# A change to a kernel

A Trainium2 kernel in Tile. Each change is traced through the code before it is run; then its result is given, and at the end why.

## The inputs

From the reference program:

~~~python
kernel_name = 'mk_gnn_preln_d1_gnn_r8_bad59f'
def setup_inputs(seed: int=0):
    np.random.seed(seed)
    _w = jnp.asarray
    def _rec_inputs():
        import jax
        import jax.numpy as jnp
        _gk = jax.random.key(seed)
        x = -0.0003713 + 1 * jax.random.normal(jax.random.fold_in(_gk, 1), (12500, 256), jnp.float32)
        src = jax.random.randint(jax.random.fold_in(_gk, 2), (200000,), 0, 12500, jnp.int32)
        dst = jnp.minimum((12500 * jax.random.uniform(jax.random.fold_in(_gk, 3), (200000,)) ** 2.0).astype(jnp.int32), 99999)
        _o = jnp.argsort(dst, stable=True)
        src = src[_o]
        dst = dst[_o]
        return (x, src, dst)
    x, src, dst = _rec_inputs()
    def _L0_gnn_setup():
        import jax, jax.numpy as jnp
        import numpy as np
        N, HID, HEADS = (6250, 256, 8)
        D = HID // HEADS
        E = 100000
        def _gnn_layer(x, edge_index, Wq, bq, Wk, bk, Wv, bv, Wskip, bskip, gamma, beta):
            n = x.shape[0]
            src, dst = (edge_index[0], edge_index[1])
            q = (x @ Wq + bq).reshape(n, HEADS, D)
            k = (x @ Wk + bk).reshape(n, HEADS, D)
            v = (x @ Wv + bv).reshape(n, HEADS, D)
            logits = jnp.einsum('ehd,ehd->eh', q[dst], k[src]) / jnp.sqrt(jnp.float32(D))
            seg_max = jax.ops.segment_max(logits, dst, num_segments=n)
            expv = jnp.exp(logits - seg_max[dst])
            denom = jax.ops.segment_sum(expv, dst, num_segments=n)
            attn = expv / denom[dst]
            agg = jax.ops.segment_sum(attn[:, :, None] * v[src], dst, num_segments=n)
            out = agg.reshape(n, HID) + (x @ Wskip + bskip)
            h = jax.nn.gelu(out, approximate=False)
            y = x + h
            mu = jnp.mean(y, axis=-1, keepdims=True)
            var = jnp.var(y, axis=-1, keepdims=True)
            return (y - mu) / jnp.sqrt(var + 1e-05) * gamma + beta
        key = jax.random.key(seed)
        ks = jax.random.split(key, 12)
        s = 0.02
        x = jax.random.normal(ks[0], (N, HID), dtype=jnp.float32)
        edge_index = jax.random.randint(ks[1], (2, E), 0, N, dtype=jnp.int64)
        Wq = jax.random.normal(ks[2], (HID, HID), dtype=jnp.float32) * s
        bq = jnp.zeros((HID,), dtype=jnp.float32)
        Wk = jax.random.normal(ks[3], (HID, HID), dtype=jnp.float32) * s
        bk = jnp.zeros((HID,), dtype=jnp.float32)
        Wv = jax.random.normal(ks[4], (HID, HID), dtype=jnp.float32) * s
        bv = jnp.zeros((HID,), dtype=jnp.float32)
        Wskip = jax.random.normal(ks[5], (HID, HID), dtype=jnp.float32) * s
        bskip = jnp.zeros((HID,), dtype=jnp.float32)
        gamma = jnp.ones((HID,), dtype=jnp.float32)
        beta = jnp.zeros((HID,), dtype=jnp.float32)
        return {'x': x, 'edge_index': edge_index, 'Wq': Wq, 'bq': bq, 'Wk': Wk, 'bk': bk, 'Wv': Wv, 'bv': bv, 'Wskip': Wskip, 'bskip': bskip, 'gamma': gamma, 'beta': beta}
    _L0_gnn_all = _L0_gnn_setup()
    _L0_gnn_in = {k: v for k, v in _L0_gnn_all.items() if k in ('Wq', 'bq', 'Wk', 'bk', 'Wv', 'bv', 'Wskip', 'bskip', 'gamma', 'beta')}
    del _L0_gnn_all
    return {'x': x, 'src': src, 'dst': dst, 'L0_gnn_Wq': _L0_gnn_in['Wq'], 'L0_gnn_bq': _L0_gnn_in['bq'], 'L0_gnn_Wk': _L0_gnn_in['Wk'], 'L0_gnn_bk': _L0_gnn_in['bk'], 'L0_gnn_Wv': _L0_gnn_in['Wv'], 'L0_gnn_bv': _L0_gnn_in['bv'], 'L0_gnn_Wskip': _L0_gnn_in['Wskip'], 'L0_gnn_bskip': _L0_gnn_in['bskip'], 'L0_gnn_gamma': _L0_gnn_in['gamma'], 'L0_gnn_beta': _L0_gnn_in['beta']}
~~~

## The kernel

This version passes the check below. Parts that the changes do not touch are left out, as marked.

~~~python
import bisect
import math
from contextlib import ExitStack
import concourse.bass as bass
import concourse.tile as tile
from concourse import mybir
from concourse._compat import with_exitstack
# ... lines 8 to 13 stand in the diff
AF = mybir.ActivationFunctionType
OP = mybir.AluOpType
# ... lines 16 to 21 left out
PSUM = bass.MemoryType.PSUM
DRAM = bass.MemoryType.DRAM
P = 128
HEADS = 8
BIG = 1.0e38
OFF = 1 << 20
EPS = 1e-5
S = 8
K = 3
CH = K * P
WN = 64
NARROW = {0: 0, 2: 32, 1: 64, 3: 96}
WNN = 32
USED = {WNN: 30, WN: 60}
FIN_FIRST, WALKED = 15, 47
HALF = P // 2
SURE = 51
DENSE = 16
SKIP = 6128
FIRST = 72
RUNS = (16, 7, 6, 5, 5, 4, 4, 4, 4, 3, 3, 3, 3, 3, 3, 3)
ROUNDS = ((0, 4), (4, 8), (8, 12), (12, 16))
# ... lines 44 to 49 stand in the diff
NOWHERE = 96.0
IN_RANGE = "every node's number in the tables made on the chip is clamped to the list of nodes"
@with_exitstack
def gnn_kernel(ctx: ExitStack, tc: tile.TileContext, x, src, dst, Wq, bq, Wk, bk, Wv, bv,
               Wskip, bskip, gamma, beta, out):
    nc = tc.nc
    N, HID = x.shape
    E = src.shape[0]
# ... lines 58 to 60 left out
    KV = 2 * HID
    NBLK = N // P + 1
    NP = NBLK * P
    NB = next(n for n in (7, 6, 5, 4, 3, 2, 1) if NBLK % n == 0)
    assert HID % P == 0 and NP + P <= OFF and NBLK <= P and N > P
    dram = ctx.enter_context(tc.tile_pool(name="dram", bufs=1, space=DRAM))
# ... lines 67 to 72 stand in the diff
    w_q = consts.tile([P, KC, HID], F32, name="w_q")
    one_row = consts.tile([3, P], BF16, name="one_row")
    b_q3 = consts.tile([3, HID], BF16, name="b_q3")
# ... lines 76 to 82 stand in the diff
        return nc.sync.dma_start(t, w.rearrange("(c p) n -> p c n", p=P))
    def rows(t, a, queue=nc.scalar):
        return queue.dma_start(t, bass.AP(tensor=a.tensor, offset=a.offset,
                                          ap=[[0, t.shape[0]], [1, HID]]))
    def pieces(b3, b, scale):
        with tc.tile_pool(name="pcs", bufs=1) as pool:
            left = pool.tile([3, 3, HID], F32, name="left")
            t = pool.tile([3, 3, HID], BF16, name="piece")
            own = pool.tile([3, 3], F32, name="piece_of")
            nc.gpsimd.iota(own, pattern=[[-1, 3]], base=0, channel_multiplier=1,
# ... lines 93 to 113 left out
        ps = psum.tile([P, KC, P], F32, name="ps_t")
# ... lines 115 to 118 left out
    def norm_stats(pool, t, mean, rstd):
        n = t.shape[1]
        st = pool.tile([P, n, 6], F32, name="st")
        mv = pool.tile([P, n, 2], F32, name="mv")
# ... lines 123 to 128 left out
    def project(plan, check):
# ... lines 130 to 134 left out
        group = [g for g, n in enumerate(sizes) for _ in range(n)]
        def aside(zero, biases):
            nc.gpsimd.dma_start(h_tab[NP:, :], zero)
            rows(gam, gamma, nc.gpsimd)
# ... lines 139 to 145 stand in the diff
            for _ in range(LATER):
                yield 1
            yield from make_near(tc, near, near_n)
        with tc.tile_pool(name="proj_c", bufs=1) as cpool, \
                tc.tile_pool(name="proj", bufs=2) as pool, \
                tc.tile_pool(name="proj_ps", bufs=2, space=PSUM) as psum:
            def load():
                g = len(x_in)
# ... lines 154 to 156 left out
                xt = pool.tile([P, 4, HID], F32, name="x_in", bufs=5)[:, :n, :]
# ... lines 158 to 167 left out
            def measure(i):
                g = group[i]
                b, n = i - starts[g], sizes[g]
                if b == 0:
                    st = pool.tile([P, 4, 6], F32, name="st", bufs=3)
                    mv = pool.tile([P, 4, 2], F32, name="mv", bufs=4)[:, :n, :]
# ... lines 174 to 183 left out
            def scales(g):
                _, mv, nr, sd = at[g]
                nc.vector.reciprocal(nr[:, :, 1], sd)
                nc.vector.scalar_tensor_tensor(nr[:, :, 0], mv[:, :, 0], -1.0, nr[:, :, 1],
                                               op0=OP.mult, op1=OP.mult)
            def normalise(i):
# ... lines 190 to 194 left out
                nc.scalar.activation(h_of[g][:, b, :], x_in[g][:, b, :], AF.Relu,
                                     scale=nr[:, b, 1:2], bias=nr[:, b, 0:1])
# ... lines 197 to 202 stand in the diff
                ps = psum.tile([P, KC, P], F32, name="ps_t")
                h = h_of[group[i]][:, i - starts[group[i]], :]
                for c in range(KC):
                    nc.tensor.transpose(ps[:, c, :], h[:, c * P:(c + 1) * P], ident)
                hT = pool.tile([P, KC, P], F32, name="hT", bufs=4)
                nc.scalar.copy(hT, ps)
                return hT
            x_in, at, h_of, turned = [], {}, {}, {}
# ... lines 211 to 216 stand in the diff
            for t, w in ((w_kv[:, :, :HID], Wk), (w_kv[:, :, HID:], Wv)):
# ... lines 218 to 224 stand in the diff
                nc.tensor.transpose(warm[:, 0, :], ident, ident)
            measured = summed = counted = scaled = normalised = ahead = 0
            rooted, waiting, full, ends = [], [], [], [a + n for a, n in zip(starts, sizes)]
            filler, rest = aside(zero, biases), 0
            def stats(g):
# ... lines 230 to 258 left out
            for i in range(NBLK):
# ... lines 260 to 294 left out
                nc.vector.tensor_tensor(kvo[:, b, :], ps_kv, b_kv, op=OP.add)
                if b == n - 1:
# ... lines 297 to 303 stand in the diff
                        normal_to(4)
                        turn_to(3)
                    if i == 1:
                        stats(3)
# ... lines 308 to 311 left out
                    if i == 3:
                        stats(4)
# ... lines 314 to 320 left out
                if rest == 0:
                    rest = next(plan, NBLK)
# ... lines 323 to 327 left out
    def queries(q_tab):
        with tc.tile_pool(name="qry", bufs=2) as pool, \
                tc.tile_pool(name="qry_ps", bufs=2, space=PSUM) as psum:
# ... lines 331 to 358 left out
        rstd = pool.tile([P, n], F32, name="rstd2")
# ... lines 360 to 369 left out
    NST = next(n for n in range(K, P)
               if S * ((n - 1) * (CH - 1) + KL * P - 1) >= E - SKIP + ROOM)
# ... lines 372 to 375 left out
    pl = ctx.enter_context(tc.tile_pool(name="plan", bufs=1))
# ... lines 377 to 379 left out
    own = pl.tile([P, KC, HEADS], F32, name="own_heads")
# ... lines 381 to 384 left out
    pen_tab = dram.tile([NST, 2, S, CH + 1], BF16, name="pen_tab")
    run_tab = dram.tile([P, SIDE * sum(RUNS) + P], F32, name="run_tab")
    cnt_tab = dram.tile([P, NBLK, DENSE], I16, name="cnt_tab")
    with tc.tile_pool(name="pln", bufs=1) as pool, tc.tile_pool(name="pln_e", bufs=1) as ep, \
            tc.tile_pool(name="pln_ps", bufs=1, space=PSUM) as psum:
        with tc.manual_schedule():
            project(*make_plan(tc, pool, ep, psum, src, dst, N, HOLDS, NST, NT, dram, ident,
                               flag, idx, d0_row, slot_row, e_tab, pen_tab, run_tab, own))
    fits = nc.values_load(flag[0:1, 0:1], min_val=0, max_val=1)
    many = nc.values_load(flag[0:1, 2:3], min_val=0, max_val=1)
# ... lines 395 to 402 stand in the diff
        queries(q_tab)
        walk_partitions(tc, src, dst, N, NP, HID, ident, flag, q_tab, kv_tab, gtab, dram)
        with tc.tile_pool(name="gfin", bufs=2) as pool, \
                tc.tile_pool(name="gfin_c", bufs=1) as cpool, \
                tc.tile_pool(name="gfin_ps", bufs=2, space=PSUM) as psum:
            b_s = cpool.tile([P, HID], F32, name="b_s")
            bet = cpool.tile([P, HID], F32, name="bet")
            for t, a in ((b_s, bskip), (bet, beta)):
# ... lines 411 to 437 left out
    return bass.AP(tensor=a.tensor, offset=a.offset + first + n - 1, ap=[a.ap[0], [-1, n]])
def fetch_edges(nc, t, a, E, C):
    full, rest = divmod(E, C)
# ... lines 441 to 474 left out
    nc.gpsimd.dma_start(hd_d, bass.AP(tensor=dst.tensor, offset=dst.offset + SKIP + HOLDS - SPARE - 1,
                                      ap=[[HOLDS, S - 1], [1, SPARE + 2]]))
# ... lines 477 to 494 left out
    nc.gpsimd.iota(own, pattern=[[-P // D, own.shape[1]], [1, HEADS]], base=0,
                   channel_multiplier=0, allow_small_or_imprecise_dtypes=True)
# ... lines 497 to 499 left out
    step = pool.tile([NST, 1], F32, name="step")
    nc.gpsimd.iota(step, pattern=[[0, 1]], base=0, channel_multiplier=STEP,
                   allow_small_or_imprecise_dtypes=True)
    slot = pool.tile([NST, CH], F32, name="slot_n")
    nc.gpsimd.iota(slot, pattern=[[1, CH]], base=0, channel_multiplier=0,
                   allow_small_or_imprecise_dtypes=True)
# ... lines 506 to 510 left out
    nc.gpsimd.dma_start(hd, bass.AP(tensor=hd_d.tensor, offset=hd_d.offset,
                                  ap=[[0, NST], [SPARE + 2, S - 1], [1, SPARE + 2]]))
    nc.gpsimd.dma_start(ld, bass.AP(tensor=dst.tensor, offset=dst.offset + E - 1,
                                  ap=[[0, NST], [1, 1]]))
# ... lines 515 to 551 left out
        less = pool.tile([P, DENSE + 1, FIRST], BF16, name="less", tag="dch")
        part = pool.tile([P, DENSE + 1], BF16, name="part")
# ... lines 554 to 582 left out
        ps = psum.tile([P, DENSE + 1], F32, name="ps_w")
# ... lines 584 to 596 left out
        at = pool.tile([NST, S], F32, name="at_f")
# ... lines 598 to 604 left out
        last = pool.tile([NST, S], F32, name="last")
# ... lines 606 to 687 left out
        nc.vector.tensor_tensor(d0, d0, last, op=OP.min)
# ... lines 689 to 694 left out
        nc.vector.tensor_tensor(turn, turn, last, op=OP.min)
# ... lines 696 to 709 left out
        nc.gpsimd.dma_start(d0_row, bass.AP(tensor=d0_d.tensor, offset=d0_d.offset,
                                          ap=[[0, 1], [1, NST * S]]))
# ... lines 712 to 778 left out
        line = pool.tile([1, 3, S], F32, name="line")
# ... lines 780 to 811 left out
        done = ep.tile([1, 2, F], F32, name="done2", tag="chk_d")
        done, more_b = done[:, 0], done[:, 1]
# ... lines 814 to 829 left out
        nc.vector.tensor_scalar(full, done, float(P), None, op0=OP.is_ge)
# ... lines 831 to 842 left out
        one = pool.tile([1, F], F32, name="one", tag="ge_t")
# ... lines 844 to 859 left out
        nc.gpsimd.dma_start(wide, bass.AP(tensor=gvu_d.tensor, offset=gvu_d.offset,
                                        ap=[[0, P], [F, 3], [1, F]]))
# ... lines 862 to 868 left out
        ps = psum.tile([2, P], F32, name="ps_w")
# ... lines 870 to 907 left out
        ps = psum.tile([1, 3, P], F32, name="ps_w")
# ... lines 909 to 926 left out
def make_near(tc, near, near_n):
    nc = tc.nc
    wide = S * WN
    with tc.tile_pool(name="near", bufs=1) as pool:
# ... lines 931 to 944 left out
        for out, cols in ((near, wide), (near_n, near_n.shape[1])):
# ... lines 946 to 985 left out
            if cols < wide:
                ends = pool.tile([6 * S, 1], F32, name="near_e")
                nc.gpsimd.tensor_sub(ends, pick[:, 3:4], pick[:, 5:6])
                for a, w in ((0, WNN), (P, WN)):
                    first = slice(a, a + 4 * w, w)
                    nc.gpsimd.tensor_scalar(out[:, first], grp[:, first], ends, None,
# ... lines 992 to 998 stand in the diff
    SUMS = HID + HEADS
# ... lines 1000 to 1002 left out
    NT = table.shape[1]
    NPAIR = slot_row.shape[1]
    tab = table.rearrange("s n d -> (s n) d")
    NB2 = (h_tab.shape[0] - WN) // (2 * P)
    NR = sum(RUNS)
    latest, stored_out = {}, {}
    def twice(b, n=2):
        return b[:, None, :].to_broadcast([3, n, HID])
# ... lines 1011 to 1013 left out
    def keep(ins):
        before = latest.get(ins.ins.engine)
        if before is not None:
            behind(ins, before)
        latest[ins.ins.engine] = ins.ins.name
        return ins
# ... lines 1020 to 1026 left out
    class Pair:
        own, depth, room = "", 2, None
# ... lines 1029 to 1082 left out
        def skip(self, part=None):
            if not part:
                self.ps = self.ps_o()
                self.keep(nc.tensor.matmul(self.ps, one_row, twice(b_s3), start=True, stop=False,
                                           skip_group_check=True))
# ... lines 1088 to 1095 left out
        def gelu(self):
            self.keep(nc.scalar.activation(self.g, self.ps, AF.Gelu))
        def stats(self):
            self.keep(nc.vector.tensor_add(self.g, self.g, self.h))
            self.measured(self.g)
        def measured(self, g):
            st = self.pool.tile([P, 2, 6], F32, name="st" + self.own)
            self.mv = self.pool.tile([P, 2, 2], F32, name="mv" + self.own, bufs=self.depth)
            for b in range(2):
                self.keep(nc.vector.bn_stats(st[:, b, :], g[:, b, :]))
            for b in range(2):
# ... lines 1107 to 1116 stand in the diff
            for b in range(2):
                self.keep(nc.scalar.activation(self.g[:, b, :], self.g[:, b, :], AF.Identity,
                                               scale=self.rstd[:, b:b + 1],
                                               bias=self.nm[:, b:b + 1]))
        def centred(self):
            for b in range(2):
# ... lines 1123 to 1150 stand in the diff
            if self.nodes is None:
                self.found()
            self.put(self.two(out, self.nodes[b]), self.block(self.y, b), queue)
        def put(self, rows, y, queue):
            before = latest[queue.engine] if self.keep is keep else None
            ins = self.keep(queue.dma_start(rows, y))
            if before in stored_out:
                behind(ins, stored_out[before])
            if before:
                stored_out[ins.ins.name] = stored_out.get(before, before)
            tc.declare_no_dep(ins.ins, group="stores", reason="a node's row is the same in every block")
            tc.add_to_no_dep_group("stores", ins.ins)
    class Half(Pair):
        own, depth = "_l", 4
# ... lines 1165 to 1175 left out
        def spare(self, n):
            return self.room[:, 2 * SUMS + 4 * HID:][:, :n]
# ... lines 1178 to 1197 left out
        def store(self, part, queue=nc.sync):
            self.put(self.rows_of(out, self.nodes[part]), self.parts(self.y)[part], queue)
    rest = []
    with ExitStack() as es:
        def pool_of(name, bufs, **kw):
            return es.enter_context(tc.tile_pool(name=name, bufs=bufs, **kw))
        one = pool_of("wk1", 1)
        gath = pool_of("gath", 6)
        early = pool_of("early", 3)
        hold = pool_of("hold", 2)
        hot = pool_of("hot", 2)
# ... lines 1209 to 1211 left out
        hot_ps = pool_of("hot_ps", 2, space=PSUM)
        xt_ps = pool_of("xt_ps", 1, space=PSUM)
        ag_ps = pool_of("ag_ps", 1, space=PSUM)
        ones = one.tile([P, 1], F32, name="ones")
# ... lines 1216 to 1221 stand in the diff
        low = one.tile([P, P], BF16, name="low")
        less_b = one.tile([P, 1], F32, name="less_b")
        nc.vector.memset(pin, BIG)
        wden = []
        for i in range(2):
            t = one.tile([P, S, HEADS], F32, name=f"wden{i}")
            nc.vector.memset(t, 1.0)
            wden.append(t)
        def nodes(c):
            return loaded(d0_row[0:1, c * S:(c + 1) * S], N - 1)
        dummy = one.tile([1, 2], F32, name="dummy")
        nc.vector.memset(dummy, 1.0)
        def table_of(function):
            keep(nc.scalar.activation(dummy[:, 1:2], dummy[:, 0:1], function))
        def tiles_of(c):
            return KL if c == NST - 1 else K
        step = [dict() for _ in range(NST + 3)]
        def where(s):
            return (0, NARROW[s], WNN) if s in NARROW else (s // 2 - 1, s % 2 * WN, WN)
        def prefetch(c):
            g = step[c]
            g["et"] = early.tile([6 * S, CH], BF16, name="et")
            keep(nc.sync.dma_start(g["et"], e_tab[c]))
        def penalties(c):
            g = step[c]
            g["pen"] = early.tile([P, CH + 1], BF16, name="pen", bufs=2)
            keep(nc.sync.dma_start(g["pen"], bass.AP(
# ... lines 1249 to 1261 left out
        def turn_windows(c, part):
            g = step[c]
            tiles = (range(1), range(1, 3))[part]
            ps = hot_ps.tile([P, 2, KC, P], F32, name="ps_hot")[:, :len(tiles)]
            for r, i in enumerate(tiles):
                for k in range(KC):
                    keep(nc.tensor.transpose(ps[:, :, k, r::2] if part else ps[:, 0, k, :],
                                             g["hw"][:, i, k * P:(k + 1) * P], ident))
            turns(latest[PE], (1, 2)[part])
            g["hwT"] = hold.tile([P, 2, KC, P], F32, name="hwT", bufs=1)[:, :len(tiles)]
# ... lines 1272 to 1281 stand in the diff
            for b in range(n):
                for k in range(KC):
# ... lines 1284 to 1290 stand in the diff
                ins = nc.gpsimd.indirect_dma_start(
                    out=t[:, s, :], out_offset=None, in_=kv_tab[:, :],
                    in_offset=bass.IndirectOffsetOnAxis(ap=idx[:, s, j, c:c + 1], axis=0))
# ... lines 1294 to 1298 left out
        waiting = []
# ... lines 1300 to 1306 left out
        def turns(behind, n=1):
            for _ in range(n):
                if waiting:
                    gather_row(*waiting.pop(0), behind)
        def gather_next(c, j):
            if c + 2 < NST and j < tiles_of(c + 2):
                t = gath.tile([P, S, KV], F32, name="kv")
                step[c + 2].setdefault("kv", []).append(t)
# ... lines 1315 to 1321 stand in the diff
            turns(latest[PE], (1, 0, 0, 2)[i])
            keep(nc.scalar.activation(step[c]["to_e"][:, i, :], ps[:, :CH], AF.Relu, scale=-1.0,
                                      bias=ones))
        def hot_n(c, j):
            n = near_n.shape[1]
            if j == 0:
                step[c]["to_n"] = (hot.tile([P, K, n], F32, name="to_n", bufs=1) if c < NST - 1
                                   else done[0].spare(n)[:, None, :])
            ps = hot_ps.tile([P, S * WN], F32, name="ps_hot")[:, :n]
# ... lines 1331 to 1333 left out
            keep(nc.scalar.activation(step[c]["to_n"][:, j, :], ps, AF.Relu, scale=-1.0,
                                      bias=ones))
        def spread(c, j, half):
# ... lines 1337 to 1347 stand in the diff
            g = step[c]
            assert all(row[1:3] != (c, j) for row in waiting)
            k = g["kv"][j][:, 4 * half:4 * half + 4, :HID].rearrange("p (a b) d -> p a b d", a=2)
            keep(nc.vector.tensor_tensor(k, g["qe", half].rearrange("p b a d -> p a b d"), k,
# ... lines 1352 to 1418 left out
        def add_up(c, i, tiles=range(K)):
# ... lines 1420 to 1424 left out
                g["ps", i] = (hot_ps.tile([P, 2 * HID], F32, name="ps_hot")
                              if i == 1 or i == 2 and c > NST - 3 else
                              ag_ps.tile([P, 2 * HID], F32, name="ps_a"))[:, :SUMS]
# ... lines 1428 to 1470 left out
        rest = due[NST]
        extra = [m for m in rest if m >= SURE]
        rest = [m for m in rest if m < SURE]
# ... lines 1474 to 1517 left out
            ps = hot_ps.tile([P, KC, DENSE], F32, name="ps_hot")
# ... lines 1519 to 1524 left out
            ps = hot_ps.tile([P, KC, KC, P], F32, name="ps_hot")
# ... lines 1526 to 1531 left out
            ps = hot_ps.tile([P, KC, DENSE], F32, name="ps_hot")
# ... lines 1533 to 1545 left out
            ps = hot_ps.tile([P, KC + 1, P], F32, name="ps_hot")
# ... lines 1547 to 1579 left out
                ps = hot_ps.tile([P, KC, 2, P], F32, name="ps_hot")
# ... lines 1581 to 1592 left out
                ps = hot_ps.tile([P, 2 * P], F32, name="ps_hot")
# ... lines 1594 to 1607 left out
                self.ps = hot_ps.tile([P, 2, P], F32, name="ps_hot")
# ... lines 1609 to 1617 left out
                self.ps = hot_ps.tile([P, KC, P + 1], F32, name="ps_hot")
# ... lines 1619 to 1624 left out
        def dense_rows(c):
# ... lines 1626 to 1632 left out
            ps = hot_ps.tile([P, KC + 1, P], F32, name="ps_hot")
# ... lines 1634 to 1639 left out
            ps = hot_ps.tile([P, SUMS], F32, name="ps_hot")[:DENSE]
            for h in range(HEADS):
# ... lines 1642 to 1645 left out
                for k in range(KC):
                    keep(nc.tensor.matmul(ps[:, cols], z[:, k * P + h * DENSE:k * P + (h + 1) * DENSE],
                                          wv[:, k, own_cols], start=False, stop=k == KC - 1,
                                          skip_group_check=True))
                keep(nc.tensor.matmul(ps[:, h:h + 1], den[:, at], ones[0:1, :], start=True,
                                      stop=True, skip_group_check=True))
            keep(nc.scalar.copy(row, ps[:, HEADS:]))
            keep(nc.scalar.copy(weight, ps[:, :HEADS]))
            yield
            keep(nc.sync.dma_start(table[0, :DENSE, HEADS:], row))
            keep(nc.sync.dma_start(table[0, :DENSE, :HEADS], weight))
            yield
        assert ONCE[1] - ONCE[0] == NB2 and ONCE[1] < FIN_FIRST + WALKED
        def dense(c):
            return Dense(c - ONCE[0], c) if ONCE[0] <= c < ONCE[1] else None
        prefetch(0)
        runs = listed_runs()
        windows(0)
        prefetch(1)
        windows(1)
# ... lines 1666 to 1669 left out
        tiles = [None] * -(-NR // FOUR)
        counts = counted(tiles)
        def count(upto):
            nonlocal_next = count.next
            while nonlocal_next is not None and nonlocal_next < upto:
                tiles[nonlocal_next] = marks(runs, nonlocal_next)
# ... lines 1676 to 1679 left out
            hot_e(0, i)
        count(4)
# ... lines 1682 to 1687 stand in the diff
            spread(0, 0, half)
        count(12)
# ... lines 1690 to 1695 stand in the diff
        for i in range(S // 2):
            hot_e(1, i)
        gather(1, 0, latest[ACT])
        for j in range(K - 1):
            for half in range(2):
                times(0, j, half)
                spread(0, j + 1, half)
            count(len(tiles) if j else 16)
# ... lines 1704 to 1709 left out
        done, banks = [], {}
        def room(i, parts=2):
            if i % 2 == 0:
                room.tile = gath.tile([P, S, KV], F32, name="kv").rearrange("p s d -> p (s d)")
            half = S * KV // parts
# ... lines 1715 to 1739 left out
        for c in range(NST - 1):
            a = dense(c)
            pair_next = None
            if c in due:
                pair_next = Pair(fin, due[c][0],
                                 lambda: hot_ps.tile([P, 2, KC, P], F32, name="ps_hot"),
# ... lines 1746 to 1750 left out
            if c == NST - 2:
# ... lines 1752 to 1754 left out
                for each in (c, c + 1):
# ... lines 1756 to 1764 stand in the diff
                for half in range(2):
                    times(c, K - 1, half)
                    spread(c + 1, 0, half)
# ... lines 1768 to 1772 left out
                    a.turn()
# ... lines 1774 to 1781 stand in the diff
                    if c == NST - 2:
                        halves_of(HALF, last_nodes, last_rows)
                        done[2].fetch_h()
# ... lines 1785 to 1790 left out
                if before and c < NST - 2:
# ... lines 1792 to 1818 left out
                a.turn()
# ... lines 1820 to 1827 stand in the diff
            if c == ONCE[1]:
# ... lines 1829 to 1832 left out
            if before:
                before.scale()
                before.store(0)
# ... lines 1836 to 1877 left out
            next(ending, None)
            if a:
                a.sums()
            if pair:
                table_of(AF.Gelu)
            if pair:
                pair.skip(0)
            if a:
                a.add()
# ... lines 1887 to 1896 left out
            if pair:
# ... lines 1898 to 1903 stand in the diff
            turn_windows(c + 2, 1)
            if c + 3 < NST:
# ... lines 1906 to 1921 stand in the diff
            add_up(c, 0, range(K - 1))
            penalties(c + 2)
            hot_e(c + 2, 3)
            before, pair = pair, pair_next
# ... lines 1926 to 1928 left out
        assert all(next(e, None) is None for e in (making, ending)) and count.next is None
        a, c = NST - 2, NST - 1
        assert pair and before and not pair_next and len(done) == 4
        older, early_two, last = pair, done[:2], done[2:]
# ... lines 1933 to 1939 stand in the diff
            p.fetch_sums("whole")
        for p in (before, older):
            p.found(keep)
        older.divisors()
        older.divide(nc.gpsimd)
# ... lines 1945 to 1947 left out
        older.skip()
# ... lines 1949 to 1953 left out
        for p in early_two:
            p.fetch_x(nc.gpsimd)
        hot_n(c, 0)
        older.add()
        early_two[0].turn()
# ... lines 1959 to 1961 left out
        turn_back(c)
        weigh(a, 2, halves[0])
        early_two[0].divisors()
        early_two[0].divide(nc.gpsimd)
        table_of(AF.Gelu)
        older.gelu()
# ... lines 1968 to 1976 stand in the diff
        for i in range(3):
# ... lines 1978 to 2009 left out
        last[1].skip()
        last[0].skip()
        for b in range(2):
            before.store(b)
        last[0].fetch_sums()
        last[1].fetch_sums(queue=nc.gpsimd)
        last[1].fetch_x(nc.gpsimd)
        older.centred()
        for p in early_two:
# ... lines 2019 to 2025 stand in the diff
            def held(ins):
                return keep(ins) if ins.ins.engine in (SP, ACT) else ins
            with tc.If(many > 0):
                for n, m in enumerate(extra):
                    p = Pair(fin, m, lambda: hot_ps.tile([P, 2, KC, P], F32, name="ps_hot"),
                             lambda: ag_ps.tile([P, 2 * HID], F32, name="ps_a").rearrange(
                                 "p (b d) -> p b d", b=2), held)
# ... lines 2033 to 2043 stand in the diff
                p.divide()
# ... lines 2045 to 2057 stand in the diff
            p.root()
# ... lines 2059 to 2065 stand in the diff
def walk_partitions(tc, src, dst, N, NP, HID, ident, flag, q_tab, kv_tab, table, dram):
    nc = tc.nc
    E = src.shape[0]
    KV = kv_tab.shape[1]
# ... lines 2070 to 2072 left out
    T = 8
    C = -(-E // (P * T)) * T
    NCHUNK = C // T
    NBLK = NP // P
# ... lines 2077 to 2083 left out
    with tc.tile_pool(name="zero", bufs=1) as pool:
# ... lines 2085 to 2097 left out
    same = edge.tile([P, C], F32, name="same")
    slot = edge.tile([P, C], I32, name="slot")
    label = edge.tile([P, 2], F32, name="label")
    with tc.tile_pool(name="prep", bufs=1) as pool:
# ... lines 2102 to 2107 left out
        own = pool.tile([P, 1], F32, name="own")
        nc.gpsimd.iota(own, pattern=[[0, 1]], base=NP, channel_multiplier=1,
                       allow_small_or_imprecise_dtypes=True)
# ... lines 2111 to 2113 left out
        nc.vector.scalar_tensor_tensor(d, first, own, d, op0=OP.mult, op1=OP.add)
# ... lines 2115 to 2201 left out
        part = (firsts, prev_a[:, T, :])
        labT = pool.tile([P, 2, P], F32, name="labT")
        ps = psum.tile([P, 2, P], F32, name="ps_lab")
# ... lines 2205 to 2233 left out
        step = pool.tile([P, P], F32, name="step")
        nc.gpsimd.iota(step, pattern=[[-1, P]], base=0, channel_multiplier=1,
                       allow_small_or_imprecise_dtypes=True)
# ... lines 2237 to 2239 left out
        before = pool.tile([P, 2, P], F32, name="before")
# ... lines 2241 to 2268 left out
        step = one.tile([P, P], F32, name="s_step")
        nc.gpsimd.iota(step, pattern=[[1, P]], base=0, channel_multiplier=-1,
                       allow_small_or_imprecise_dtypes=True)
        above = one.tile([P, P], F32, name="above")
        below = one.tile([P, P], F32, name="below")
        nc.vector.tensor_scalar(above, step, 0.0, None, op0=OP.is_gt)
        nc.vector.tensor_scalar(below, step, 0.0, None, op0=OP.is_lt)
        ones = one.tile([P, P], F32, name="ones")
        nc.vector.memset(ones, 1.0)
        part = one.tile([P, C], I32, name="part")
# ... lines 2279 to 2304 left out
        nc.tensor.matmul(ps_a, above, base, start=True, stop=True)
# ... lines 2306 to 2330 left out
            at = two.tile([P, 1], I32, name="at")
# ... lines 2332 to 2364 left out
~~~

## The check

Each version is built for the chip and then run in the instruction-level simulator with its race detector on. The run must end, and the outputs must be finite and agree with the reference within bounds. A version can fail by a data race, a semaphore race, a deadlock, NaN or inf, wrong values, a read of memory that it has not written, or a refusal by the build. The simulator fills memory that was never written with NaN and refuses most reads of bytes that still belong to an earlier tile. Tile gives a tile its slot at its first write; tiles of one tag take their slots in the order in which the code first writes them, while other ready work may be reordered; a deadlock over slots is found when the kernel is built.

## Change 1, to the kernel above

~~~diff
--- before.py
+++ after.py
@@ -8,6 +8,7 @@
 from concourse.bass import ds
 from concourse.masks import make_identity
 F32 = mybir.dt.float32
+F32R = mybir.dt.float32r
 BF16 = mybir.dt.bfloat16
 I16 = mybir.dt.int16
 I32 = mybir.dt.int32
@@ -44,6 +45,7 @@
 SIDE, FOUR = 2, 4
 ONCE = (2, 51)
 START, WARM = 4, 18
+QBUFS = 1, 2
 LANDED, GATHERED, ASIDE, LATER = 2, 4, 12, 14
 PAD = 127.0
 ROOM = 128
@@ -67,6 +69,7 @@
     consts = ctx.enter_context(tc.tile_pool(name="consts", bufs=1))
     h_tab = dram.tile([NP + WN, HID], F32, name="h_tab")
     kv_tab = dram.tile([NP, KV], F32, name="kv_tab")
+    xb_tab = dram.tile([NP, HID], F32, name="xb_tab")
     ident = consts.tile([P, P], F32, name="ident")
     make_identity(nc, ident)
     w_s = consts.tile([P, KC, HID], F32, name="w_s")
@@ -76,7 +79,6 @@
     b_s3 = consts.tile([3, HID], BF16, name="b_s3")
     nc.vector.memset(one_row, 1.0)
     gam = consts.tile([P, HID], F32, name="gam")
-    b_o3 = consts.tile([3, HID], BF16, name="b_o3")
     eps = consts.tile([P, 1], F32, name="eps")
     nc.vector.memset(eps, EPS)
     def weights(t, w):
@@ -139,7 +141,7 @@
             for t, w in ((w_q, Wq), (w_s, Wskip)):
                 weights(t, w)
             qscale = 1.0 / math.sqrt(D)
-            for i, (b3, scale) in enumerate(((b_q3, qscale), (b_s3, 1.0), (b_o3, 1.0))):
+            for i, (b3, scale) in enumerate(((b_q3, qscale), (b_s3, 1.0))):
                 yield from pieces(b3, biases[:, i, :], scale)
             nc.vector.tensor_scalar(w_q, w_q, qscale, None, op0=OP.mult)
             yield 1
@@ -197,6 +199,10 @@
                 if b == n - 1:
                     nc.sync.dma_start(h_tab[starts[g] * P:(starts[g] + n) * P, :]
                                       .rearrange("(p b) d -> p b d", p=P), h_of[g])
+                    nc.gpsimd.tensor_add(x_in[g], x_in[g],
+                                         beta_all[:, None, :].to_broadcast([P, n, HID]))
+                    nc.gpsimd.dma_start(xb_tab[starts[g] * P:(starts[g] + n) * P, :]
+                                        .rearrange("(p b) d -> p b d", p=P), x_in[g])
                     for _ in range(1 + (g == 1) * (5 - 3)):
                         load()
             def turn(i):
@@ -211,6 +217,7 @@
             load()
             w_kv = cpool.tile([P, KC, 2 * HID], F32, name="w_kv")
             b_kv = cpool.tile([P, 2 * HID], F32, name="b_kv")
+            beta_all = cpool.tile([P, HID], F32, name="beta_all")
             biases = cpool.tile([3, 3, HID], F32, name="biases")
             zero = cpool.tile([WN, HID], F32, name="zero")
             nc.vector.memset(zero, 0.0)
@@ -218,7 +225,7 @@
                 nc.scalar.dma_start(t, w.rearrange("(c p) n -> p c n", p=P))
             for _ in range(2):
                 load()
-            for t, a in ((b_kv[:, :HID], bk), (b_kv[:, HID:], bv)):
+            for t, a in ((b_kv[:, :HID], bk), (b_kv[:, HID:], bv), (beta_all, beta)):
                 rows(t, a)
             warm = psum.tile([P, KC, P], F32, name="ps_t")
             for _ in range(WARM):
@@ -297,7 +304,7 @@
                     nc.sync.dma_start(kv_tab[starts[g] * P:(starts[g] + n) * P, :]
                                       .rearrange("(p b) d -> p b d", p=P), kvo)
                 if i == START:
-                    for j, a in enumerate((bq, bskip, beta)):
+                    for j, a in enumerate((bq, bskip)):
                         rows(biases[:, j, :], a, nc.sync)
                 if i < START:
                     if i == 0:
@@ -395,8 +402,8 @@
     with tc.If(fits > 0) as branch:
         table = dram.tile([S, NT, SUMS], F32, name="table")
         walk_streams(tc, N, HID, NST, KL, many, ident, idx, d0_row, slot_row, near, near_n, e_tab, pen_tab,
-                     h_tab, kv_tab, table, x, out, w_q, w_s, one_row, b_q3, b_s3, b_o3,
-                     gam, beta, eps, run_tab, cnt_tab, own, Wk, bk, Wv, bv)
+                     h_tab, kv_tab, table, xb_tab, out, w_q, w_s, one_row, b_q3, b_s3,
+                     gam, eps, run_tab, cnt_tab, own, Wk, bk, Wv, bv)
     with branch.Else():
         gtab = dram.tile([NP + P, SUMS + HEADS], F32, name="gtab")
         q_tab = dram.tile([NP, HID], F32, name="q_tab")
@@ -992,7 +999,7 @@
                                             op0=OP.mult)
             yield 1
 def walk_streams(tc, N, HID, NST, KL, many, ident, idx, d0_row, slot_row, near, near_n, e_tab, pen_tab, h_tab,
-                 kv_tab, table, x, out, w_q, w_s, one_row, b_q3, b_s3, b_o3, gam, beta, eps,
+                 kv_tab, table, x, out, w_q, w_s, one_row, b_q3, b_s3, gam, eps,
                  run_tab, cnt_tab, own, Wk, bk, Wv, bv):
     nc = tc.nc
     KV = kv_tab.shape[1]
@@ -1107,10 +1114,10 @@
                 self.keep(nc.vector.bn_aggr(self.mv[:, b, :], st[:, b, :]))
         def root(self):
             self.rstd = self.pool.tile([P, 2], F32, name="rstd" + self.own, bufs=self.depth)
-            self.keep(nc.scalar.activation(self.rstd, self.mv[:, :, 1], AF.Sqrt, bias=eps))
+            self.keep(nc.vector.tensor_scalar(self.rstd, self.mv[:, :, 1], EPS, -0.5, op0=OP.add,
+                                              op1=OP.pow))
         def factors(self):
             self.nm = self.pool.tile([P, 2], F32, name="nm" + self.own, bufs=self.depth)
-            self.keep(nc.vector.reciprocal(self.rstd, self.rstd))
             self.keep(nc.vector.scalar_tensor_tensor(self.nm, self.mv[:, :, 0], -1.0, self.rstd,
                                                      op0=OP.mult, op1=OP.mult))
         def normal(self):
@@ -1123,28 +1130,15 @@
                 self.keep(nc.vector.scalar_tensor_tensor(
                     self.g[:, b, :], self.g[:, b, :], self.mv[:, b, 0:1], gam,
                     op0=OP.subtract, op1=OP.mult))
-        def raised(self, beta):
-            self.keep(nc.gpsimd.tensor_add(self.x, self.x,
-                                           beta[:, None, :].to_broadcast([P, 2, HID])))
-            self.xb = self.x
-        def inverse(self):
-            self.keep(nc.vector.reciprocal(self.rstd, self.rstd))
         def placed(self):
             for b in range(2):
                 self.keep(nc.vector.scalar_tensor_tensor(
-                    self.y[:, b, :], self.g[:, b, :], self.rstd[:, b:b + 1], self.xb[:, b, :],
+                    self.y[:, b, :], self.g[:, b, :], self.rstd[:, b:b + 1], self.x[:, b, :],
                     op0=OP.mult, op1=OP.add))
-        def shifted(self):
-            self.xb = hot_ps.tile([P, 2, HID], F32, name="ps_hot")
-            self.keep(nc.tensor.matmul(self.xb, one_row, twice(b_o3), start=True, stop=False,
-                                       skip_group_check=True))
-            for b in range(2):
-                self.keep(nc.tensor.matmul(self.xb[:, b, :], ident, self.x[:, b, :], start=False,
-                                           stop=True, skip_group_check=True))
         def scale(self, first=nc.vector, then=nc.vector):
             self.keep(first.tensor_mul(self.g, self.g,
                                        gam[:, None, :].to_broadcast([P, 2, HID])))
-            self.keep(then.tensor_add(self.y, self.g, self.xb))
+            self.keep(then.tensor_add(self.y, self.g, self.x))
         def found(self, order=lambda ins: None):
             self.nodes = loaded(slot_row[0:1, self.m, 0:2], N - P, order)
         def store(self, b, queue=nc.sync):
@@ -1216,6 +1210,8 @@
         nc.vector.memset(ones, 1.0)
         low0 = one.tile([SH, 1], F32, name="low0")
         nc.vector.memset(low0, -BIG)
+        less = one.tile([P, P], F32R, name="less")
+        nc.scalar.activation(less, ident, AF.Copy, scale=-1.0)
         pin = one.tile([P, 2 * P + 2], F32, name="pin")
         keys = one.tile([P, KC, P], F32, name="keys")
         acc = one.tile([P, KC, P + 1], F32, name="acc")
@@ -1272,10 +1268,8 @@
             keep(nc.scalar.copy(g["hwT"], ps))
         def queries(c, part):
             g = step[c]
-            if part == 0:
-                g["qw"] = hold.tile([P, 3, HID], F32, name="qw")
-            tiles = (slice(0, 1), slice(1, 3))[part]
-            n = tiles.stop - tiles.start
+            n = part + 1
+            g["qw", part] = hold.tile([P, 2, n, HID], F32R, name=f"qw{part}", bufs=QBUFS[part])
             ps = hot_ps.tile([P, 2, HID], F32, name="ps_hot")[:, :n]
             keep(nc.tensor.matmul(ps, one_row, twice(b_q3, n), start=True, stop=False,
                                   skip_group_check=True))
@@ -1284,7 +1278,14 @@
                     keep(nc.tensor.matmul(ps[:, b, :], g["hwT"][:, b, k, :], w_q[:, k, :],
                                           start=False, stop=k == KC - 1, skip_group_check=True))
             turns(latest[PE], (0, 1)[part])
-            keep(nc.scalar.copy(g["qw"][:, tiles, :], ps))
+            keep(nc.scalar.copy(g["qw", part][:, 0], ps))
+            g["rest"] = ps
+        def remainders(c, part):
+            g = step[c]
+            ps = g.pop("rest")
+            keep(nc.tensor.matmul(ps, less, g["qw", part][:, 0], start=False, stop=True,
+                                  skip_group_check=True))
+            keep(nc.scalar.copy(g["qw", part][:, 1], ps))
         def gather(c, j, behind=None):
             t = gath.tile([P, S, KV], F32, name="kv")
             for s in range(S):
@@ -1315,7 +1316,7 @@
                 waiting.extend((t, c + 2, j, s) for s in range(S))
         def hot_e(c, i):
             if i == 0:
-                step[c]["to_e"] = hot.tile([P, S // 2, CH], F32, name="to_e")
+                step[c]["to_e"] = hot.tile([P, S // 2, CH], F32R, name="to_e")
             ps = hot_ps.tile([P, S * WN], F32, name="ps_hot")
             keep(nc.tensor.matmul(ps[:, :CH], near[:, i * P:(i + 1) * P], step[c]["et"],
                                   start=True, stop=True))
@@ -1337,11 +1338,13 @@
             g = step[c]
             ps = qe_ps.tile([P, 2, 2, HID], F32, name="ps_qe")
             for a in range(2):
-                for b in range(2):
-                    r = slice(b * WN, (b + 1) * WN)
-                    keep(nc.tensor.matmul(ps[:, b, a, :],
-                                          g["to_e"][r, 2 * half + a, j * P:(j + 1) * P],
-                                          g["qw"][r, (half + a) * half, :], start=True, stop=True))
+                for i in range(2):
+                    for b in range(2):
+                        r = slice(b * WN, (b + 1) * WN)
+                        keep(nc.tensor.matmul(ps[:, b, a, :],
+                                              g["to_e"][r, 2 * half + a, j * P:(j + 1) * P],
+                                              g["qw", half][r, i, a * half, :], start=i == 0,
+                                              stop=i == 1))
             g["qe", half] = ps
             turns(latest[PE], ((1, 1), (1, 2), (1, 1))[j][half])
         def times(c, j, half):
@@ -1682,6 +1685,7 @@
         for part in range(2):
             turn_windows(0, part)
             queries(0, part)
+            remainders(0, part)
         gather(0, 1, latest[ACT])
         count(8)
         for half in range(2):
@@ -1690,6 +1694,7 @@
         for part in range(2):
             turn_windows(1, part)
             queries(1, part)
+            remainders(1, part)
         for j in range(2, K):
             gather(0, j, latest[ACT])
         windows(2)
@@ -1756,9 +1761,6 @@
                     step[each]["nodes"] = loaded(d0_row[0:1, each * S:(each + 1) * S], N - 1, keep,
                                                  (SP, ACT))
                 halves_of(0, last_nodes, last_rows)
-                beta_all = done[1].spare(HID)
-                keep(nc.sync.dma_start(beta_all, bass.AP(tensor=beta.tensor, offset=beta.offset,
-                                                         ap=[[0, P], [1, HID]])))
                 for p in done:
                     p.fetch_h()
             if c == NST - 2:
@@ -1774,8 +1776,6 @@
                 if before:
                     before.factors()
                     before.normal()
-                    if c < NST - 2:
-                        before.shifted()
                 total(c, K - 1)
                 if c:
                     weigh(c - 1, K - 1)
@@ -1820,8 +1820,6 @@
             if before:
                 before.factors()
                 before.normal()
-            if before:
-                before.shifted()
             total(c, K - 1)
             spread(c + 1, 0, 0)
             spread(c + 1, 0, 1)
@@ -1898,6 +1896,7 @@
                 pair.add()
             next(making, None)
             hot_e(c + 2, 0)
+            remainders(c + 2, 0)
             ahead = dense(c + 1)
             if ahead:
                 ahead.load()
@@ -1906,16 +1905,16 @@
                 prefetch(c + 3)
             if pair:
                 pair.gelu()
+                table_of(AF.Exp)
             next(ending, None)
             turn(c + 1, 1)
             if pair:
                 pair.stats()
             if pair:
-                table_of(AF.Sqrt)
                 pair.root()
-                table_of(AF.Exp)
             queries(c + 2, 1)
             hot_e(c + 2, 1)
+            remainders(c + 2, 1)
             next(making, None)
             spread(c + 1, K - 1, 1)
             hot_e(c + 2, 2)
@@ -1933,7 +1932,6 @@
         halves = slice(0, S // 2), slice(S // 2, S)
         for p, i in zip(done, (1, 3, 2, 0)):
             own_bank(p, i)
-        before.raised(beta_all)
         before.scale(nc.gpsimd, nc.gpsimd)
         last[1].fetch_h()
         for p in early_two:
@@ -1968,9 +1966,6 @@
         older.stats()
         early_two[1].divisors()
         early_two[1].divide(nc.gpsimd)
-        older.raised(beta_all)
-        for p in early_two:
-            p.raised(beta_all)
         for i in range(3):
             add_up(a, i, range(1, 2))
         products(c)
@@ -2019,7 +2014,6 @@
             p.more(nc.vector)
             p.measure()
             p.centred()
-        table_of(AF.Sqrt)
         for p in [older] + early_two:
             p.root()
         if extra:
@@ -2033,11 +2027,10 @@
                     p.own, p.room = "_m", room(2 * n, 1)
                     p.fetch(held)
                     for stage in (p.turn, p.skip, p.divisors, p.divide, p.add, p.gelu,
-                                  p.stats, p.root, p.factors, p.normal, p.shifted, p.scale):
+                                  p.stats, p.root, p.factors, p.normal, p.scale):
                         stage()
                     for b in range(2):
                         p.store(b)
-        table_of(AF.Gelu)
         for p in (older, early_two[0], last[0], early_two[1], last[1]):
             if p in last:
                 p.divisors()
@@ -2045,13 +2038,9 @@
                 p.add()
                 p.gelu()
             else:
-                p.inverse()
                 p.placed()
                 for part in range(2 if p is older else 4):
                     p.store(part, nc.sync if p is older else nc.gpsimd)
-        for p in last:
-            p.shifted()
-        table_of(AF.Sqrt)
         for p in last:
             p.more(nc.vector)
             p.measure()
@@ -2059,7 +2048,6 @@
         for p in last:
             p.centred()
         for p in last:
-            p.inverse()
             p.placed()
             for part in range(4):
                 p.store(part, nc.sync if p is last[0] or part == 3 else nc.scalar)
~~~

### Trace

1. The hunks, in order.
- `F32R` and `QBUFS = 1, 2` are added.
- DRAM `xb_tab` [12544, 256] is added, and `b_o3` goes.
- `pieces` runs for two biases instead of three.
- `normalise` adds `beta_all` into `x_in[g]` on GpSimd and stores it to `xb_tab`.
- `beta_all` [128, 256] is loaded with `rows`; row 2 of `biases` is no longer loaded.
- `walk_streams` takes `xb_tab` as `x`.
- `root` becomes add and pow on VectorE. `raised`, `inverse` and `shifted` go, and `self.xb` becomes `self.x`.
- `less` [128, 128] F32R holds minus the identity.
- `queries` writes tags `qw0` and `qw1` of `hold`, with `bufs=QBUFS[part]`, and keeps its PSUM tile in `g["rest"]`.
- `remainders` is new: one matmul and one copy.
- `to_e` becomes F32R, and `spread` gains a loop over `i`.
- Two prologue loops and the main loop call `remainders`. The `table_of(AF.Sqrt)` calls and one `table_of(AF.Gelu)`, the `shifted` calls and the `raised` calls go.

2. `xb_tab`: who writes the bytes? `x_in[g]` is sliced to n blocks, and the store uses the same `"(p b) d -> p b d"` view as the `h_tab` store above it. Every row that `h_tab` gets below NP, `xb_tab` gets too. The add follows the ScalarE Relu reads of the same tile in program order, and Tile tracks that write-after-read. `beta_all` is filled by `rows(t, a)` in the loop before the blocks start. All operands are in SBUF, which GpSimd may touch. The row pitch is HID, as in `x`.

3. Is the third bias still needed? `biases[:, 2, :]` is unwritten now, but `pieces` reads only i = 0 and 1, and both users of `b_o3` are removed. The Else branch still loads `bet` from `beta` itself, and `x` there is the kernel's own argument.

4. Arithmetic of `root`: rstd = (var + 1e-5)^-0.5. The reciprocal is gone from `factors` and `inverse` is gone, so it is not inverted twice. `nm = -mean * rstd` holds. `placed` and `scale` add `self.x`, which already includes beta. The values agree with the old formula.

5. `spread` in PSUM. `ps_qe` is [128, 2, 2, 256] F32, so index b selects a 2 KiB bank. Row tile b = 0 (partitions 0-63) writes only bank 0, and b = 1 only bank 1; two row tiles never share a bank. Within bank b the order is a=0 i=0 (start), a=0 i=1, a=1 i=0 (start), a=1 i=1. By the Trainium skill's PSUM page a start clears the written-bits of the whole bank but not its data; a=0 is complete by then. The sum is right. The index `a * half` gives 0,0 for half 0 (n = 1) and 0,1 for half 1 (n = 2), the old rows 0, 0, 1, 2.

6. `remainders` in PSUM. `ps` is one bank, opened by the `one_row` matmul with start. A later matmul with `start=False` adds -hi where bits are set, leaving the remainder. ScalarE's copy of hi precedes it, since the matmul reads that copy. The tile `ps_hot` stays held from `queries` to `remainders`; with two slots one other tile at a time can pass. In the main loop `hot_e(c + 2, 0)` and perhaps `next(making, None)` lie between. The bodies of `making` are partly left out, so this stays open.

7. Slots of the new `qw` tags. Old: `hold.tile([P, 3, HID], F32, name="qw")` in a pool with bufs 2. New: `bufs=QBUFS[part]`, so `qw0` has one slot and `qw1` two. Can `qw0` of step c+1 be written while `qw0` of step c is still to be read? The prologue is printed and settles it:
- `for part in range(2): turn_windows(0, part); queries(0, part); remainders(0, part)` gives `qw0` of step 0 the only slot.
- `spread(0, 0, half)` for both halves reads step 0's tiles for j = 0.
- `for part in range(2): turn_windows(1, part); queries(1, part); remainders(1, part)`: `queries(1, 0)` makes a second `qw0`, whose first write is `nc.scalar.copy(g["qw", part][:, 0], ps)`. It needs the slot.
- After that come `hot_e(1, i)` and `for j in range(K - 1): for half in range(2): times(0, j, half); spread(0, j + 1, half)`. With K = 3 these include `spread(0, 1, 0)` and `spread(0, 2, 0)`. Both read `g["qw", half]` with g = step[0] and half 0: the first `qw0`.

8. Could the scheduler move those spreads ahead of the copy? The matmuls in `spread` are wrapped in `keep`, which calls `behind(ins, before)` on the last instruction of the same engine. On TensorE the chain is: `queries(1, 0)` matmuls, `remainders(1, 0)` matmul, later `spread(0, 1, 0)`, then `spread(0, 2, 0)`. The `remainders(1, 0)` matmul reads step 1's `qw0[:, 0]`, so it needs ScalarE's copy. The copy needs the slot. The slot is released only after all accessors of step 0's `qw0`, the last being `spread(0, 2, 0)`. That matmul is behind `remainders(1, 0)`. The cycle closes: copy → release → `spread(0, 2, 0)` → `remainders(1, 0)` → copy.

9. Is there another slot or an early end? `bufs=1` fixes the tag's count in `hold`, and the name `qw0` differs from `qw1`, so the two slots of `qw1` do not help. `qw1` itself is fine here: step 0 and step 1 take one slot each. `hwT` with bufs=1 is no parallel case, since its readers in `queries` are issued before the next `turn_windows`. The lines between the two prologue loops and the spread loop that are left out cannot remove the printed later reads.

10. Remaining places. `table_of` calls only touch `dummy`, so their removal changes no result. `less` is written from `ident` by ScalarE before use, and -1 is exact. The matmul operands of F32R pair with F32R on both sides. SBUF growth in `hold` is 10 KiB against 6 KiB for the query tiles; the total cannot be formed.

11. Weighing: the arithmetic, the PSUM groups and `xb_tab` hold. The single slot of `qw0` makes a cycle in the prologue that no schedule avoids, because `keep` fixes TensorE's order. A deadlock over slots is found at build, ahead of any run. The forecast is a deadlock.

Verdict before the run: it deadlocks (chance of passing: 5 in 100).

### Result

The version deadlocked.

~~~text
DeadlockException: Deadlock detected!
Tile qw0_2698 (needed by I-2703, InstTensorCopy from kernel.py::1281) is waiting for a slot of tag 'qw0' (without tag= or offset=, a tile's tag is its name) of pool 'hold' (bufs=1); all of that tag's slots are held by qw0_2567.
If the tiles on a line above must be live at the same time, raise bufs= for their tag or give some of them another tag.
  line 2349, in kernel: with _tile.TileContext(nc) as tc:
~~~

## Trying a fix

Steps 7 and 8 found it: `qw0_2567` is step 0's query tile, `qw0_2698` is step 1's, and I-2703 is the copy in `queries(1, 0)`. The first entry of `QBUFS` must be two; `qw1` already has its two.

~~~diff
--- before.py
+++ after.py
@@ -46,5 +46,5 @@
 ONCE = (2, 51)
 START, WARM = 4, 18
-QBUFS = 1, 2
+QBUFS = 2, 2
 LANDED, GATHERED, ASIDE, LATER = 2, 4, 12, 14
 PAD = 127.0
~~~

With two slots per tag, steps 0 and 1 coexist as the old two `qw` slots allowed, and step 2 waits only for step 0's readers. The query tiles grow from 10 to 12 KiB per partition, against 6 KiB before the change. The SBUF total cannot be formed from the printed lines, so an overflow is the main risk. A second risk is `ps_hot`, held from `queries` to `remainders` across partly printed code. Chance of passing: 62 in 100.

The patched version was refused by the build.

~~~text
DOES NOT COMPILE: (TensorScalarPtr: I-8596)Source Kernel "kernel:"File "kernel.py",line 1117 [INTERNAL_ERROR] [NCC_IXCG864] ISA check failed
 6# 0x0000564842C5059B in bin/walrus_driver
[cut]
~~~

### A second try, on top of the first

The slot deadlock is gone, and a second fault that it hid now shows: codegen refuses I-8596, a `TensorScalarPtr`, at line 1117 with NCC_IXCG864; the stack is cut. Counting from the diff, line 1117 is the `tensor_scalar` in `root`, set there by the change. Its operands are plain SBUF columns: `mv[:, :, 1]` was read and `rstd` written there before. New are the instruction form and `OP.add` with `OP.pow`; `pow` on VectorE is likely what the check refuses. The repair must supply 1/sqrt(var + EPS) by instructions the passing kernel built: the `Sqrt` activation with `bias=eps`, then `reciprocal`. Both belong in `root`, so `factors` and `placed` still find a finished `rstd` and nothing inverts twice. No other printed line uses `pow`.

~~~diff
--- before.py
+++ after.py
@@ -1115,6 +1115,6 @@
         def root(self):
             self.rstd = self.pool.tile([P, 2], F32, name="rstd" + self.own, bufs=self.depth)
-            self.keep(nc.vector.tensor_scalar(self.rstd, self.mv[:, :, 1], EPS, -0.5, op0=OP.add,
-                                              op1=OP.pow))
+            self.keep(nc.scalar.activation(self.rstd, self.mv[:, :, 1], AF.Sqrt, bias=eps))
+            self.keep(nc.vector.reciprocal(self.rstd, self.rstd))
         def factors(self):
             self.nm = self.pool.tile([P, 2], F32, name="nm" + self.own, bufs=self.depth)
~~~

The refused instruction is gone, and both replacements built and ran in the passing kernel. `eps` is still passed to `walk_streams`, and `rstd` is inverted once. The removed `table_of(AF.Sqrt)` calls only touched `dummy`; the build places table loads itself. VectorE now waits for ScalarE inside `root`, in program order, so no cycle is added. The F32R matmuls, the long-held `ps_hot` and untested numerics remain as risks. Chance of passing: 72 in 100.

The patched version passed the check.

The last run confirms that `QBUFS = 2, 2` and the restored `Sqrt` with `reciprocal` pass together; the patched version was not run on a chip. The deadlock is cured, and `root` gives up its move to VectorE. The run did not test `pow` alone. In the first try, "must be two" is too strong: moving step 1's `queries` calls behind the spread loop may also mend the prologue, but whether one slot then does for the main loop rests on left-out lines, since its `queries(c + 2, 0)` call is not printed, and no run tested it. In the second try, "must" is too strong as well: another instruction form that the ISA check takes could also do.

## Why change 1 failed

The rule that decides the deadlock is Tile's: a slot is freed only after all accessors of its tile. The reads and TensorE's pinned order are in the code. Before the change the single tag `qw` used both buffers of `hold`, so step 1's tile never waited for step 0's.

The second fault has its own rule. Codegen checks each instruction against the ISA, so a formula that is right in arithmetic can still be refused as an instruction. The run shows the refusal of the `tensor_scalar` in `root`; that `OP.pow` on VectorE is the refused part stays likely. Before the change, `Sqrt` on ScalarE and `reciprocal` on VectorE kept these lines buildable.

On a chip. The build stops while the instructions are being ordered, so no program exists and nothing reaches a chip.

The trace in hindsight. Steps 7 and 8 decided the deadlock and hold. Step 4 checked the formula of `root` but not whether the build takes its instruction, and step 11 named no second fault; the first try's run showed one. Step 9 speaks of left-out lines between the prologue loops and the spread loop, but those lines are all printed, part of them in the diff. Step 6 left the slots of `ps_hot` open and step 10 the SBUF total. The patched version keeps those calls, gives `qw0` a second slot and passes, so neither stops it; the total itself still cannot be formed from the printed lines.

To carry over. When a change gives a tile a new tag or another number of `bufs`, follow each tag to the last read of the old tile and compare it with the first write of the next, along with any pinned engine order such as `keep`. When a change computes a formula with a new instruction, check whether the build takes that form as well as the arithmetic.
